# A change to a kernel

A Trainium2 kernel in raw Bass. Each change is traced through the code before it is run; then its result is given, and at the end why.

## The inputs

From the reference program:

~~~python
kernel_name = 'mk_flamingo_gated_d4_seqx_r4_f0add8'
~~~

The reference program's inputs, by name, type and shape:

~~~text
x: float32 [8, 256, 256]
ctx_768: float32 [8, 77, 192]
mask_BxS_bf1: bool [8, 256]
mask_BxS2_bf1: bool [8, 77]
g_xattn: float32 [4]
g_ffn: float32 [4]
L0_xattn_Wq: float32 [256, 128]
L0_xattn_Wk: float32 [192, 128]
L0_xattn_Wv: float32 [192, 256]
L0_xattn_W_film_in: float32 [256, 512]
L0_xattn_b_film_in: float32 [512]
L0_xattn_W_film_out: float32 [256, 512]
L0_xattn_b_film_out: float32 [512]
L0_xattn_g_norm_in: float32 [256]
L0_xattn_b_norm_in: float32 [256]
L0_xattn_g_norm_out: float32 [256]
L0_xattn_b_norm_out: float32 [256]
L0_xattn_g_ffn: float32 [256]
L0_xattn_b_ffn: float32 [256]
L0_xattn_W1: float32 [256, 1024]
L0_xattn_b1: float32 [1024]
L0_xattn_W2: float32 [1024, 256]
L0_xattn_b2: float32 [256]
L0_xattn_log_dt: float32 [256]
L0_xattn_A_re: float32 [256, 64]
L0_xattn_A_im: float32 [256, 64]
L0_xattn_C_re: float32 [256, 64]
L0_xattn_C_im: float32 [256, 64]
L0_xattn_D_skip: float32 [256]
L0_xattn_mod_gate: float32 []
L0_ffn_w_router: float32 [256, 8]
L0_ffn_w1: float32 [8, 256, 1024]
L0_ffn_b1: float32 [8, 1024]
L0_ffn_w2: float32 [8, 1024, 256]
L0_ffn_b2: float32 [8, 256]
L1_xattn_w_q: float32 [256, 1024]
L1_xattn_w_k: float32 [192, 1024]
L1_xattn_w_v: float32 [192, 1024]
L1_xattn_w_out: float32 [1024, 256]
L1_xattn_b_out: float32 [256]
L1_ffn_W1: float32 [8, 256, 1024]
L1_ffn_b1: float32 [8, 1024]
L1_ffn_W2: float32 [8, 1024, 256]
L1_ffn_b2: float32 [8, 256]
L1_ffn_Wr: float32 [256, 8]
L1_ffn_br: float32 [8]
L2_xattn_Wq: float32 [256, 1024]
L2_xattn_Wk: float32 [192, 1024]
L2_xattn_Wv: float32 [192, 1024]
L2_xattn_Wout: float32 [1024, 256]
L2_xattn_bout: float32 [256]
L2_ffn_router_w: float32 [8, 256]
L2_ffn_gate_w: float32 [8, 704, 256]
L2_ffn_up_w: float32 [8, 704, 256]
L2_ffn_down_w: float32 [8, 256, 704]
L3_xattn_Wq: float32 [256, 512]
L3_xattn_Wk: float32 [192, 512]
L3_xattn_Wv: float32 [192, 512]
L3_xattn_Wo: float32 [512, 256]
L3_xattn_bo: float32 [256]
L3_ffn_Wg: float32 [16, 256]
L3_ffn_We_gate: float32 [16, 128, 256]
L3_ffn_We_up: float32 [16, 128, 256]
L3_ffn_We_down: float32 [16, 256, 128]
L3_ffn_Ws_gate: float32 [512, 256]
L3_ffn_Ws_up: float32 [512, 256]
L3_ffn_Ws_down: float32 [256, 512]
L3_ffn_Wsg: float32 [1, 256]
~~~

## The kernel

This version passes the check below. Parts that the changes do not touch are left out, as marked.

~~~python
import math
from contextlib import ExitStack
import concourse.bass as bass
from concourse import mybir
F32 = mybir.dt.float32
F16 = mybir.dt.float16
U32 = mybir.dt.uint32
U8 = mybir.dt.uint8
ALU = mybir.AluOpType
ACT = mybir.ActivationFunctionType
X = mybir.AxisListType.X
P = 128
B, S, D = 8, 256, 256
# ... lines 14 to 43 left out
def build(nc, a, out):
    ctx = ExitStack()
    with ctx:
# ... lines 47 to 116 left out
        s_pc = sem("piece_split")
# ... lines 118 to 1349 left out
        class KGen:
# ... lines 1351 to 1368 left out
            def act_part(self):
# ... lines 1370 to 1386 left out
                self.store()
# ... lines 1388 to 1495 left out
            def store(self):
                act.wait_ge(self.s_st, 1)
                for half in range(2):
                    act.dma_start(kdram[half * P:(half + 1) * P, 0:127, :].rearrange("d j c -> d (j c)"),
                                  self.zero[:, 0:254]).then_inc(self.s_kd, 16)
                for e in range(8):
                    act.dma_start(kdram[:, 127:127 + S, :].rearrange("(g e) (a b) c -> e a g (b c)", e=8, b=16)[e],
                                  self.kp[16 * e:16 * e + 16].rearrange("p g b c -> p g (b c)")).then_inc(self.s_kd, 16)
# ... lines 1504 to 1877 left out
            def act_dense():
                dense.act_part()
                for c in range(4):
                    act.drain().then_inc(s_xr[c], 16)
            def either(eng, sparse, full):
                if dense is None:
                    return sparse()
                with eng.If(fits_of(eng, F.route.layer)):
                    sparse()
                with eng.Else():
                    full()
            prog["dve"].append(lambda: either(dve, lambda: F.walk(dve.Fori, SortedDVE(F)), dense and dense.dve_part))
            prog["act"].append(lambda: either(act, act_part, dense and act_dense))
            prog["pe"].append(lambda: either(pe, lambda: F.walk(pe.Fori, SortedPE(F)), dense and dense.pe_part))
        def ffn(f):
            prog["dve"].append(f.dve_part)
            prog["act"].append(f.act_part)
            prog["pe"].append(f.pe_part)
        by_expert = lambda t, e, j: wgt[:, bass.ds(t, 1), bass.ds(e, 1)].rearrange("p a b -> p (a b)")
        e0 = Sorted("moe0", [P] * 8, ACT.Relu, False, route(0))
        experts(e0)
        finish_stage()
        norm(n1 := Norm("n1", x, keep=Area(ROUTE_END).f32(NT, D), reloads=1))
        attn_stage(a1 := Attn("a1", J_X1, J_X1 + 1, 1024, 64, 1, False), stage[0])
        stage[0] += 1
        e1 = Sorted("moe1", [P] * 8, ACT.Gelu, False, route(1))
        experts(e1, Ffn("dense1", 0, 4, [P] * 8, ACT.Gelu, None, None, False, 72, 9, by_expert, x, area=ONEHOT, experts=e1, before=f0))
        finish_stage()
        norm(n2 := Norm("n2", x, keep=Area(ROUTE_END).f32(NT, D), reloads=2))
        attn_stage(a2 := Attn("a2", J_X2, J_X2 + 1, 1024, 128, 2, True, a1), stage[0])
        stage[0] += 1
        cols2 = [P] * 5 + [64]
        e2 = Sorted("moe2", cols2, ACT.Silu, True, route(2), before=e0)
        experts(e2)
        finish_stage()
        norm(n3 := Norm("n3", x, keep=Area(ROUTE_END).f32(NT, D), reloads=3))
        attn_stage(a3 := Attn("a3", J_X3, J_X3, 512, 64, 3, False, a2), stage[0])
        stage[0] += 1
        route(3)
        up3s = lambda w, g, k, j: w[:, g * 1024 + k * 512 + j * P:g * 1024 + k * 512 + (j + 1) * P]
        down3s = lambda w, j: w[:, 2048 + j * D:2048 + (j + 1) * D]
        shared = lambda t, e, j: wgt[:, bass.ds(t, 1), 16:17].rearrange("p a b -> p (a b)")
        ffn(f3 := Ffn("shared3", J_SH, 0, [P] * 4, ACT.Silu, up3s, down3s, True, None, None, shared, x, single=True))
        finish_stage()
        up3 = lambda w, g, k, j: w[:, 768 * j + g * D + k * P:768 * j + g * D + (k + 1) * P]
        down3 = lambda w, j: w[:, 768 * j + 512:768 * (j + 1)]
        by_pack = lambda t, e, j: wgt[:, bass.ds(t, 1), bass.ds(4 * e + j, 1)].rearrange("p a b -> p (a b)")
        ffn(Ffn("moe3", J_E3, 2, [P] * 4, ACT.Silu, up3, down3, True, None, None, by_pack, x, each=True, before=f3))
        finish_stage()
        class Piece:
            def __init__(self, src, rows_, n, job=None, at=0, first=False, last=False, dram=None):
                self.src, self.rows, self.n, self.job, self.at = src, rows_, n, job, at
                self.first, self.last, self.dram = first, last, dram
                self.number = len(pieces)
                self.staged = sum(p.dram is not None for p in pieces)
                self.last_of_group = False
                pieces.append(self)
        pieces = []
        def job_pieces(job, parts):
            r = []
            for n, (src, rows_, at) in enumerate(parts):
                w = src.shape[1]
                r.append(Piece(src, rows_, w, job=job, at=at, first=n == 0, last=n == len(parts) - 1).number)
            return r
        def halves(name):
            v = a[name]
            h = v.shape[1] // 2
            return [(v[:, 0:h], v.shape[0], 0), (v[:, h:2 * h], v.shape[0], h)]
        def expert_pieces(name, layer, cuts):
            r = []
            for e in range(8):
                for n, (c0, c1) in enumerate(cuts):
                    at = c0 + (8 if layer < 2 and n == 1 else 0)
                    r.append(Piece(a[name][e][:, c0:c1], P, c1 - c0,
                                   dram=wd[layer][e][:, at:at + c1 - c0]).number)
                if layer == 2:
                    r.append(Piece(a[name + "r"][e], 64, D, dram=wd[2][e][:, 4096:4096 + D]).number)
            pieces[r[-1]].last_of_group = True
            return r
        HOOKS = {}
# ... lines 1958 to 1966 stand in the diff
        BESIDE[a1] = expert_pieces("we1", 1, full_cuts)
# ... lines 1968 to 1974 stand in the diff
            HOOKS[F] = {3 + 3 * n: p for n, p in enumerate(ps_)}
        late = []
        for e in range(4):
            v = a["we3"][e]
            late += job_pieces(J_E3 + e, [(v[:, 0:1536], P, 0), (v[:, 1536:3072], P, 1536)])
        BESIDE[a3] = late[0:2]
        STREAM += [a3] + late[2:]
        def sp_piece(sp):
            def load(n):
                p = pieces[n]
                if n >= 2:
                    sp.wait_ge(s_pc, n - 1)
                sp.dma_start(raw[0:p.rows, n % 2, 0:p.n], p.src).then_inc(s_raw[n % 2], 16)
            def store(n):
                if n < 0 or pieces[n].dram is None:
                    return
                p = pieces[n]
                sp.wait_ge(s_pc, n + 1)
                sp.dma_start(p.dram.rearrange("p (h n) -> p h n", h=2), stg[:, p.staged % 2, :, 0:p.n].bitcast(F32))\
                    .then_inc(s_sto[p.staged % 2], 16)
            return load, store
        def pool_piece(pool):
            def split(n):
                p = pieces[n]
                pool.wait_ge(s_raw[n % 2], 16 * (n // 2 + 1))
                if n in gates:
                    pool.wait_ge(s_end[2], gates[n])
                if p.first and p.job >= 2:
                    pool.wait_ge(s_wfree, p.job - 1)
                if p.dram is not None and p.staged == 0:
                    pool.wait_ge(s_wdb, 128)
                if p.dram is not None and p.staged >= 2:
                    pool.wait_ge(s_sto[p.staged % 2], 16 * (p.staged // 2))
                at = p.at if p.dram is None else 0
                to = stg[:, p.staged % 2] if p.dram is not None else wsp[0:p.rows, p.job % 2]
                height = p.rows if p.dram is None else P
                if height > p.rows:
                    pool.memset(raw[p.rows:P, n % 2, 0:p.n], 0.0)
                    pool.drain()
                blocks = [(c, min(c + 1024, p.n)) for c in range(0, p.n, 1024)]
                if n == STREAM[0]:
                    for k in range(KD):
                        w0, w1 = (raw[:, n % 2, 256 + 512 * k + D * j:512 + 512 * k + D * j] for j in range(2))
                        pool.tensor_tensor(xn[:, 2 + k], w0, xn[:, 1], ALU.mult)
                        pool.drain()
                        pool.tensor_tensor(w1, w1, xn[:, 2 + k], ALU.add)
                        pool.tensor_tensor(w0, w0, xn[:, 0], ALU.mult)
                    pool.drain()
                if n in STREAM[0:2]:
                    v = raw[:, n % 2, p.n - 1024:p.n]
                    pool.tensor_scalar(v, v, sc[:, 8:9], 1.0, ALU.mult, ALU.mult)
                    pool.drain()
                for c0, c1 in blocks:
                    v = raw[0:height, n % 2, c0:c1]
                    pool.tensor_scalar(v, v, WSCALE, 1.0, ALU.mult, ALU.mult)
                pool.drain()
                for c0, c1 in blocks:
                    pool.tensor_copy(to[:, 0, at + c0:at + c1], raw[0:height, n % 2, c0:c1])
                pool.drain()
                for c0, c1 in blocks:
                    pool.tensor_tensor(to[:, 1, at + c0:at + c1], raw[0:height, n % 2, c0:c1],
                                       to[:, 0, at + c0:at + c1], ALU.subtract)
                pool.drain().then_inc(s_pc, 1)
                if p.last:
                    pool.drain().then_inc(s_w, 1)
            return split
        tmpw = wsp[:].rearrange("p a h n -> p (a h n)").bitcast(F32)
        b2r = tmpw[0:20, 0:D]
        ctxr = tmpw[0:CP, 20 * D:20 * D + KC * GA]
        rwr = tmpw[:, 20 * D + KC * GA:20 * D + KC * GA + NRC]
        frr = tmpw[0:33, 20 * D + KC * GA + NRC:26 * D + KC * GA + NRC]
        s_tmp = sem("temporaries_loaded")
        N_TMP = 16 * 7
        s_zero = sem("skip_cleared")
        @block.sync
        def _(sp):
            sp.dma_start(cst[:], a["cst"]).then_inc(s_const, 16)
            sp.dma_start(xT[:].rearrange("p a b c -> p (a b c)")[:, 0:8 * D].bitcast(F32), a["s4"]).then_inc(s_const, 16)
            sp.dma_start(LDT, a["ldt"].partition_broadcast(P)).then_inc(s_const, 16)
            sp.dma_start(sc[:], a["sc"].partition_broadcast(P)).then_inc(s_const, 16)
            sp.dma_start(mk8[:], a["cmask"].partition_broadcast(P)).then_inc(s_const, 16)
            sp.dma_start(tm8[:], a["tmask"]).then_inc(s_const, 16)
            sp.wait_ge(s_zero, 1)
            sp.dma_start(dsk[0:P:16, :], a["dskip"]).then_inc(s_const, 16)
            sp.dma_start(b1c[:], a["b1"]).then_inc(s_const, 16)
            sp.dma_start(ctxr, a["ctx"]).then_inc(s_tmp, 16)
            sp.dma_start(xn[:, 0:2].rearrange("p a b -> p (a b)"), a["rows"][0:2 * D].partition_broadcast(P)).then_inc(s_tmp, 16)
            sp.dma_start(frr[:, 0:2 * D], a["rows"][0:2 * D].partition_broadcast(33)).then_inc(s_tmp, 16)
            sp.dma_start(frr[:, 2 * D:6 * D], a["rows"][R_FI * D:(R_FI + 4) * D].partition_broadcast(33)).then_inc(s_tmp, 16)
            sp.dma_start(rwr, a["wr"]).then_inc(s_tmp, 16)
            sp.dma_start(b2r[0:17], a["b2"].rearrange("a (e n) -> (a e) n", n=D)).then_inc(s_tmp, 16)
            sp.dma_start(b2r[17:20], a["brow"].rearrange("(a n) -> a n", a=3)).then_inc(s_tmp, 16)
            sp.dma_start(x[:], a["x"]).then_inc(s_x, 16)
            def biases():
                sp.wait_ge(s_cdone, 1)
                for h in range(2):
                    sp.dma_start(b2m[32 * h:32 * h + 1, 0, :], b2s[0:1, h]).then_inc(s_tmp, 16)
                    sp.dma_start(b2m[32 * h:32 * h + 1, 1:4, :], b2s[17:20, h]).then_inc(s_tmp, 16)
                cols = [wd[l][:, :, (N1[l] + 4096) // 2:(N1[l] + 4352) // 2] for l in range(2)]
                for l in range(2):
                    b1v = b1c[:, 8 + 64 * l:72 + 64 * l].rearrange("p (e n) -> p e n", e=8)
                    sp.dma_start(wd[l][:, :, 2048:2056].rearrange("e p n -> p e n"), b1v).then_inc(s_wdb, 16)
                    sp.dma_start(cols[l].rearrange("e p n -> p e n"), zeros.rearrange("p (e n) -> p e n", e=8)).then_inc(s_wdb, 16)
                sp.wait_ge(s_wdb, 64)
                for l in range(2):
                    for h in range(2):
                        sp.dma_start(cols[l][:, 32 * h, :], b2s[1 + 8 * l:9 + 8 * l, h].bitcast(F32)).then_inc(s_wdb, 16)
            load, store = sp_piece(sp)
            for step_ in STREAM:
                if step_ == "film rows":
                    continue
                if isinstance(step_, Sorted):
                    step_.sp_part(sp, lambda t: t in HOOKS[step_] and load(HOOKS[step_][t]))
                elif isinstance(step_, Attn):
                    beside = BESIDE[step_]
                    def between(T):
                        j = T // 2 + 2
                        if j < len(beside) and T % 2 == 0:
# ... lines 2093 to 2100 stand in the diff
                    if step_ == pieces_before_experts:
                        biases()
                    load(step_)
                    store(step_ - 1)
                    if pieces[step_].last_of_group:
                        store(step_)
            for s in s_end:
                sp.wait_ge(s, stage[0])
            sp.dma_start(out, x[:]).then_inc(s_out, 16)
            sp.wait_ge(s_out, 16)
        @block.gpsimd
        def _(pool):
            start_carrier(pool)
            pool.memset(dsk[:], 0.0).then_inc(s_zero, 1)
            for col, (s, n) in enumerate(credits):
                pool.memset(spare[:, col:col + 1], 0.0).then_inc(s, n)
            pool.memset(ones[:], 1.0)
            pool.memset(eps_t[:], EPS)
            pool.memset(zeros, 0.0)
            pool.memset(b2m[:].rearrange("p a b -> p (a b)"), 0.0)
            pool.memset(frow[:], 0.0)
            pool.wait_ge(s_const, N_CONST)
            pool.tensor_copy(tri[:], cst[:, C_TRI:C_TRI + P])
            pool.tensor_copy(rev[:], cst[:, C_REV:C_REV + P])
            pool.wait_ge(s_tmp, N_TMP)
            n_step = [0]
            def step(i):
                n_step[0] += 1
                i.then_inc(s_pst, 1)
                pool.wait_ge(s_pst, n_step[0])
            ch = [ctxs[:, h].rearrange("p k n -> p (k n)") for h in range(2)]
            step(pool.tensor_copy(ch[0], ctxr))
            pool.tensor_tensor(ch[1], ctxr, ch[0], ALU.subtract)
            step(pool.tensor_scalar(rwr, rwr, WSCALE, 1.0, ALU.mult, ALU.mult))
            step(pool.tensor_copy(rws[:, 0], rwr))
            pool.tensor_tensor(rws[:, 1], rwr, rws[:, 0], ALU.subtract)
            step(pool.tensor_scalar(b2r, b2r, WSCALE, 1.0, ALU.mult, ALU.mult))
            step(pool.tensor_copy(b2s[:, 0], b2r))
            pool.tensor_tensor(b2s[:, 1], b2r, b2s[:, 0], ALU.subtract)
            pool.drain().then_inc(s_cdone, 1)
            def film_rows():
                gin, bin_, fi, fo = frr[:, 0:D], frr[:, D:2 * D], frr[:, 2 * D:4 * D], frr[:, 4 * D:6 * D]
                step(pool.tensor_scalar(frr[:, 2 * D:6 * D], frr[:, 2 * D:6 * D], sc[0:33, 8:9], 1.0, ALU.mult, ALU.mult))
                step(pool.tensor_scalar(fi[:, 0:D], fi[:, 0:D], 1.0, 1.0, ALU.mult, ALU.add))
                pool.tensor_scalar(fo[:, 0:D], fo[:, 0:D], 1.0, 1.0, ALU.mult, ALU.add)
                step(pool.tensor_tensor(bin_, bin_, fi[:, 0:D], ALU.mult))
                pool.tensor_tensor(fi[:, D:2 * D], fi[:, D:2 * D], bin_, ALU.add)
                step(pool.tensor_tensor(fi[:, 0:D], fi[:, 0:D], gin, ALU.mult))
                step(pool.tensor_scalar(frr[:, 2 * D:6 * D], frr[:, 2 * D:6 * D], WSCALE, 1.0, ALU.mult, ALU.mult))
                for r in (0, 32):
                    step(pool.tensor_copy(frow[r:r + 1], frr[r:r + 1, 2 * D:6 * D]))
                step(pool.tensor_tensor(frow[32:33], frr[32:33, 2 * D:6 * D], frow[32:33], ALU.subtract))
                film_steps.append(n_step[0])
            split = pool_piece(pool)
            for step_ in STREAM:
                if step_ == "film rows":
                    pool.wait_ge(s_end[2], 1)
                    film_rows()
                elif isinstance(step_, Attn):
                    for n in BESIDE[step_]:
                        split(n)
                elif isinstance(step_, Sorted):
                    SortedPool(step_, pool).run(lambda t: t - 3 in HOOKS[step_] and split(HOOKS[step_][t - 3]))
                else:
                    split(step_)
        @block.tensor
        def _(_pe):
            start_carrier(pe)
            for part in prog["pe"]:
                part()
        @block.scalar
        def _(_act):
            start_carrier(act)
            for part in prog["act"]:
                part()
        @block.vector
        def _(_dve):
            for part in prog["dve"]:
                part()
def kernel(**inputs):
    import numpy as np
    import concourse.bacc as bacc
    from concourse.bass_utils import run_bass_kernel_spmd as run
    g = {k: np.asarray(v) for k, v in inputs.items()}
    c = np.ascontiguousarray
    def kp(w, rows=P):
        k, n = w.shape
# ... lines 2188 to 2222 left out
    a["we0"] = c(np.stack([cat(kp(g["L0_ffn_w1"][e]), kp(g["L0_ffn_w2"][e])) for e in range(8)]))
# ... lines 2224 to 2228 left out
    a["we2"] = c(np.stack([cat(kp(g["L2_ffn_gate_w"][e].T), kp(g["L2_ffn_up_w"][e].T),
# ... lines 2230 to 2243 left out
~~~

## The check

Each version is built for the chip and then run in the instruction-level simulator with its race detector on. The run must end, and the outputs must be finite and agree with the reference within bounds. A version can fail by a data race, a semaphore race, a deadlock, NaN or inf, wrong values, a read of memory that it has not written, or a refusal by the build. The simulator fills memory that was never written with NaN and refuses most reads of bytes that still belong to an earlier tile. The race detector takes semaphore waits and drains, with what follows from them, as order. Queue order serves between TensorE's matmuls and transposes, except in the row-tile case below; on another engine it does not order a compute instruction's write after an earlier compute instruction's read, whatever the distance. It also counts as data races, when nothing orders them, two engines on one PSUM bank and 32-partition quadrant, reads included; two matmuls from different row tiles of one tiling mode into one bank and quadrant; and two Pool instructions in which different Q7 cores both read or both write the same 16 partitions, the cores being counted from each operand's start partition. A wait on an engine's compute instruction covers its earlier compute instructions. Most reads of SBUF or PSUM bytes last written under another tensor's name are refused, padding included.

## Change 1, to the kernel above

~~~diff
--- before.py
+++ after.py
@@ -1958,9 +1958,12 @@
         full_cuts = [(0, 2048), (2048, 4096)]
         STREAM = job_pieces(J_X0, [(a["wx0"][:, 0:1280], P, 0), (a["wx0"][:, 1280:2304], P, 1280), (a["wx0c"], CP, 2304)])
         STREAM += ["film rows"] + job_pieces(J_F0, halves("wf0"))
+        CONV_DONE = 4
         gates = {STREAM[-2]: 2, len(pieces): 2}
         pieces_before_experts = len(pieces)
-        STREAM += expert_pieces("we0", 0, full_cuts) + [e0]
+        STREAM += expert_pieces("we0", 0, full_cuts)
+        gates[len(pieces)] = CONV_DONE
+        STREAM += expert_pieces("we2", 2, [(0, 1408), (1408, 2816), (2816, 4096)]) + [e0]
         HOOKS[e0] = job_pieces(J_X1, halves("wx1")) + job_pieces(J_X1 + 1, halves("wx1c"))
         gates[len(pieces)] = n1.stage + 1
         BESIDE = {}
@@ -1968,7 +1971,7 @@
         STREAM += [a1, e1]
         HOOKS[e1] = job_pieces(J_X2, halves("wx2")) + job_pieces(J_X2 + 1, halves("wx2c"))
         gates[len(pieces)] = n2.stage + 1
-        BESIDE[a2] = expert_pieces("we2", 2, [(0, 1408), (1408, 2816), (2816, 4096)])
+        BESIDE[a2] = []
         STREAM += [a2, e2]
         HOOKS[e2] = job_pieces(J_X3, [(a["wx3"], P, 0), (a["wx3c"], CP, 2048)]) + job_pieces(J_SH, halves("ws3"))
         for F, ps_ in HOOKS.items():
@@ -2093,8 +2096,8 @@
                             load(beside[j])
                         if T % 2 == 1 and j - 2 < len(beside):
                             store(beside[j - 2])
-                    for j in range(2):
-                        load(beside[j])
+                    for n in beside[0:2]:
+                        load(n)
                     AttnSP(step_, sp).run(between)
                     assert len(beside) <= step_.G * B // 2 or step_ is a3
                 else:
~~~

### Trace

1. Hunks.
 - Hunk 1 adds `CONV_DONE = 4`. It splits the `STREAM +=` for we0 and adds `gates[len(pieces)] = CONV_DONE`. The 32 we2 pieces are now created and streamed before `e0`, touching `raw`, `stg`, `wd[2]`, `s_raw`, `s_pc` and `s_sto`.
 - Hunk 2 makes `BESIDE[a2]` empty. The gate with `n2.stage + 1` falls on another piece.
 - Hunk 3 loads `beside[0:2]` instead of two fixed indices, on SP.

2. Piece numbers.
 - wx0 gives 0..2, wf0 gives 3 and 4, and we0 (8 experts, 2 cuts) gives 5..20.
 - `gates[21] = 4`. we2 (8 experts, 3 cuts plus the "r" piece) gives 21..52.
 - HOOKS[e0] is 53..56, we1 is 57..72 and HOOKS[e1] is 73..76. Piece 77 takes the n2 gate and is now the first wx3 piece, split inside e2.
 - Creation order still equals stream order, so `s_raw[n % 2]` and `s_pc` counts keep their meaning. The n2 gate names a stage earlier than e2, so it adds no cycle.

3. Does the empty list break a2? `beside[0:2]` is empty. In `between`, T=0 gives j=2 and 2 < 0 is false; T=1 gives j-2=0 and 0 < 0 is false; later T are the same. The assert reads 0 <= G*B//2. For a1 and a3 the slice gives the same two loads as before. Closed by `j < len(beside)` and `j - 2 < len(beside)`.

4. Does piece size fit? Cuts are 1408, 1408, 1280 and 256 wide, the ones used beside a2 before. The "r" piece has 64 rows, and `pool.memset(raw[p.rows:P, ...])` fills partitions 64..127 before the split with height P. Nothing unwritten is stored.

5. Is the gate at 4 reachable before e0? Pool must see `s_end[2]` at 4 before reaching `SortedPool` for e0. The stage assignments of the conv and f0 are left out, so this stays open on the printed lines.

6. The SP loop for integer steps runs `load(step_)`, `store(step_ - 1)`, then `if pieces[step_].last_of_group: store(step_)`. By hand:
 - Step 5: load(5), then store(4), which returns because its dram is None.
 - Step 12: load(12), store(11).
 - Step 20: load(20), store(19). Piece 20 ends the we0 group, so `pieces[r[-1]].last_of_group = True` makes store(20) run too.
 - Step 21, new: load(21), then `store(step_ - 1)` = store(20) again.

7. Does anything suppress the second store(20)? The only early return is `if n < 0 or pieces[n].dram is None`, and piece 20 has a dram target. No record of stores already made exists. Before the change, `e0` followed piece 20, so no integer step came after it. After the change, piece 21 does.

8. What orders the two stores of piece 20? Its `staged` is 15, so both read `stg[:, 1]`, write the same columns of `wd[0][7]` and add 16 to `s_sto[1]`. Between them SP runs load(21), whose wait is `s_pc` >= 20, and the second store's wait is `s_pc` >= 21. Both are Pool counts and neither covers the first DMA. The Trainium skill's page "DMA: Bandwidth & Descriptors" says that two DMAs through one engine or queue are not ordered, and that only the full completion semaphore orders them. SP does not wait on `s_sto[1]` here. Two writes of the same DRAM bytes are therefore unordered.

9. Effect on Pool. Piece 22 has staged 17, slot 1, and waits `s_sto[1]` >= 16 * 8 = 128. Slot 1 stores with staged 1, 3, ..., 15 give 128 once; the repeat takes the total to 144. Every later slot 1 wait is one store early: piece 24 (staged 19) waits 144, which the repeat alone supplies.

10. The other group ends. Piece 52 is followed by e0, so it is stored once. we1 goes through `between`, once each. Consumer thresholds in `Sorted.sp_part` are left out, so whether they count the new order cannot be judged.

11. Weighing. The double store at step 21 happens on every schedule where SP reaches it, and its first consequence is an unordered pair of DMA writes to `wd[0][7]`. A hang from the gate at 4 rests on unseen stage numbers and ranks lower. The forecast is a data race.

Verdict before the run: it fails with a data race (chance of passing: 5 in 100).

### Result

The version failed with a data race.

~~~text
RaceCondition: Single-core race (core 0)
WRITE(split_experts_0) without proper synchronization with prior op WRITE(split_experts_0) that updates piece_stored_1 to 128, but this WRITE only waited on piece_stored_1 >= 112. Both are SDMA packets (numbered per (queue, engine) ring, over the whole run, in the order their producers registered them): prior is packets on HWDGE queue of SP (qSPDynamicHW) engines 0,1,2,3,4,5,6,7,8,9,10,11,12,13,14,15 (#64 on engine 0); current is packets on HWDGE queue of SP (qSPDynamicHW) engines 0,1,2,3,4,5,6,7,8,9,10,11,12,13,14,15 (#66 on engine 0): same ring (engine 0), but no packet from #64 up to (not i [cut]
Prior Instruction I-154 :  SP DMACopy wait:S[piece_split]>=21 out=[dt.float32@split_experts_0_set+3793928:[[4232, 128], [1, 2048]]] in=[dt.float32@w_staged_set+2048:[[4096, 128], [1, 2048]]] queue=qSPDynamicHW mode=Copy oob_is_err=True cce_op=AluOpType.bypass single_packet=False ant_dge_precooked=True  update:S[piece_stored_1]+=16
Current Instruction I-158 :  SP DMACopy wait:S[piece_split]>=21 out=[dt.float32@split_experts_0_set+3793928:[[4232, 128], [1, 2048]]] in=[dt.float32@w_staged_set+2048:[[4096, 128], [1, 2048]]] queue=qSPDynamicHW mode=Copy oob_is_err=True cce_op=AluOpType.bypass single_packet=False ant_dge_precooked=True  update:S[piece_stored_1]+=16
~~~

## Trying a fix

Steps 6 to 8 found this. I-154 is `store(20)` by `last_of_group`, taking `piece_stored_1` to 128; I-158 is `store(step_ - 1)` at step 21, repeating the same `split_experts_0` write. Its producer chain had waited only for 112. The repair must issue each group end once.

~~~diff
--- before.py
+++ after.py
@@ -2105,5 +2105,6 @@
                         biases()
                     load(step_)
-                    store(step_ - 1)
+                    if not pieces[step_ - 1].last_of_group:
+                        store(step_ - 1)
                     if pieces[step_].last_of_group:
                         store(step_)
~~~

Piece 20 is stored once, at its own step, so the duplicate write is gone and slot 1 counts match `p.staged` again. At step 0 the index -1 names a late piece outside any group, and `store(-1)` returned anyway. The guard adds no wait. Two risks stay unseen: the gate of 4 may be unreachable before `e0`, and consumer thresholds in `Sorted.sp_part` may assume the old order of layers. They keep the odds near even. Chance of passing: 50 in 100.

The patched version passed the check.

The run confirms that the repeated store was the fault and that one store per group end is enough. The guard cures it: it adds no wait, loses no store, and gives up neither an overlap nor a part of the change. The two risks in the forecast were guesses at left-out lines, and neither showed in this run, which was not on a chip. No other printed group end is stored twice.

## Why change 1 failed

The rule is that two writes of the same bytes by separate DMAs need something that orders them, such as a wait on the first one's completion count, even on one queue. It comes from the message, and the Trainium skill's page "DMA: Bandwidth & Descriptors" agrees. Before the change, `e0` followed piece 20, so no integer step came after a group end.

The two writes carry the same bytes.

The trace in hindsight. Steps 6 to 8 decided it, and they hold. Recounted, pieces 5..20 and 21..52, staged 15, slot 1 and the thresholds 128 and 144 hold as well. Steps 5 and 10 left open the gate at 4 and the consumer thresholds, both resting on left-out lines. The patched version keeps the gate and the new order and passes, so in the simulator neither fails. The early slot waits named in step 9 went with the repeat.

To carry over. When a group of pieces is moved in a stream whose loop stores the previous piece and also flushes at a group's end, check what now follows each group end, and count the stores per slot against the semaphore thresholds.
